# Start-up synchronisation and share of the TensorEngine row gather in the layer-1 graph aggregation block

A Trainium2 kernel in raw Bass, reviewed for correctness before it was run.

## The reference

~~~python
import numpy as np
import jax
import jax.numpy as jnp
def _softmax(x, axis=-1):
    return jax.nn.softmax(x, axis=axis)
def _gelu(x):
    return jax.nn.gelu(x, approximate=True)
def _silu(x):
    return jax.nn.silu(x)
def _sigmoid(x):
    return jax.nn.sigmoid(x)
def _layernorm(x, axis=-1, eps=1e-05):
    m = jnp.mean(x, axis=axis, keepdims=True)
    v = jnp.var(x, axis=axis, keepdims=True)
    return (x - m) / jnp.sqrt(v + eps)
def _scatter_add(tgt, idx, src, axis=0):
    return tgt.at[idx].add(src)
def _segment_sum(src, seg, n):
    return jax.ops.segment_sum(src, seg, n)
kernel_name = 'mk_gnn_ffn_d2_gnn_r32_44c3b0'
def setup_inputs(seed: int=0):
    np.random.seed(seed)
    _w = jnp.asarray
    def _rec_inputs():
        import jax
        import jax.numpy as jnp
        _gk = jax.random.key(seed)
        x = -0.0003713 + 1 * jax.random.normal(jax.random.fold_in(_gk, 1), (3125, 256), jnp.float32)
        _s = jax.random.randint(jax.random.fold_in(_gk, 2), (25000,), 0, 3125, jnp.int32)
        _d = jax.random.randint(jax.random.fold_in(_gk, 3), (25000,), 0, 3125, jnp.int32)
        _loop = jnp.arange(3125, dtype=jnp.int32)
        src = jnp.concatenate([_s, _d, _loop])
        dst = jnp.concatenate([_d, _s, _loop])
        _o = jnp.argsort(dst, stable=True)
        src = src[_o]
        dst = dst[_o]
        edge_attr_64 = 0.000279952 + 1.00013 * jax.random.normal(jax.random.fold_in(_gk, 12), (53125, 64), jnp.float32)
        return (x, src, dst, edge_attr_64)
    x, src, dst, edge_attr_64 = _rec_inputs()
    def _L0_gnn_setup():
        import jax, jax.numpy as jnp
        import numpy as np
        N_NODES = 50000
        N_EDGES = 10000
        HIDDEN = 256
        EDGE_DIM = 64
        NUM_HEADS = 8
        HEAD_DIM = HIDDEN // NUM_HEADS
        key = jax.random.key(seed)
        ks = jax.random.split(key, 9)
        s = HIDDEN ** (-0.5)
        return {'x': jax.random.normal(ks[0], (N_NODES, HIDDEN), dtype=jnp.float32), 'edge_index': jax.random.randint(ks[1], (2, N_EDGES), 0, N_NODES, dtype=jnp.int64), 'edge_attr': jax.random.normal(ks[2], (N_EDGES, EDGE_DIM), dtype=jnp.float32), 'Wq': jax.random.normal(ks[3], (HIDDEN, HIDDEN), dtype=jnp.float32) * s, 'Wk': jax.random.normal(ks[4], (HIDDEN, HIDDEN), dtype=jnp.float32) * s, 'Wv': jax.random.normal(ks[5], (HIDDEN, HIDDEN), dtype=jnp.float32) * s, 'We': jax.random.normal(ks[6], (EDGE_DIM, NUM_HEADS), dtype=jnp.float32) * EDGE_DIM ** (-0.5), 'Wo': jax.random.normal(ks[7], (HIDDEN, HIDDEN), dtype=jnp.float32) * s, 'bo': jnp.zeros((HIDDEN,), dtype=jnp.float32)}
    _L0_gnn_all = _L0_gnn_setup()
    _L0_gnn_in = {k: v for k, v in _L0_gnn_all.items() if k in ('Wq', 'Wk', 'Wv', 'We', 'Wo', 'bo')}
    del _L0_gnn_all
    def _L0_ffn_setup():
        import jax, jax.numpy as jnp
        import numpy as np
        C = 256
        HID = 1024
        E = 8
        TEMP = 1.0
        key = jax.random.key(seed)
        ks = jax.random.split(key, 7)
        x = jax.random.normal(ks[0], (8, 512, C), dtype=jnp.float32)
        W1 = jax.random.normal(ks[1], (C, HID), dtype=jnp.float32) * 0.02
        b1 = jnp.zeros((HID,), dtype=jnp.float32)
        Wg = jax.random.normal(ks[2], (HID, E), dtype=jnp.float32) * 0.02
        bg = jnp.zeros((E,), dtype=jnp.float32)
        Wd = jax.random.normal(ks[3], (E, HID, C), dtype=jnp.float32) * 0.02
        bd = jnp.zeros((E, C), dtype=jnp.float32)
        return {'x': x, 'W1': W1, 'b1': b1, 'Wg': Wg, 'bg': bg, 'Wd': Wd, 'bd': bd}
    _L0_ffn_all = _L0_ffn_setup()
    _L0_ffn_in = {k: v for k, v in _L0_ffn_all.items() if k in ('W1', 'b1', 'Wg', 'bg', 'Wd', 'bd')}
    del _L0_ffn_all
    def _L1_gnn_setup():
        import jax, jax.numpy as jnp
        import numpy as np
        N_NODES = 25000
        N_EDGES = 12500
        D = 256
        key = jax.random.key(seed)
        k1, k2, k3, k4, k5 = jax.random.split(key, 5)
        feat = jax.random.normal(k1, (N_NODES, D), dtype=jnp.float32)
        src = jax.random.randint(k2, (N_EDGES,), 0, N_NODES, dtype=jnp.int32)
        dst = jax.random.randint(k3, (N_EDGES,), 0, N_NODES, dtype=jnp.int32)
        a = float(np.sqrt(6.0 / (D + D)))
        W1 = jax.random.uniform(k4, (D, D), minval=-a, maxval=a, dtype=jnp.float32)
        W2 = jax.random.uniform(k5, (D, D), minval=-a, maxval=a, dtype=jnp.float32)
        b = jnp.zeros((D,), dtype=jnp.float32)
        return {'feat': feat, 'W1': W1, 'W2': W2, 'b': b, 'src': src, 'dst': dst}
    _L1_gnn_all = _L1_gnn_setup()
    _L1_gnn_in = {k: v for k, v in _L1_gnn_all.items() if k in ('W1', 'W2', 'b')}
    del _L1_gnn_all
    def _L1_ffn_setup():
        import jax, jax.numpy as jnp
        import numpy as np
        TOP_K = 2
        LN_EPS = 1e-05
        key = jax.random.key(seed)
        ks = jax.random.split(key, 8)
        B, S, D, E, H = (16, 1024, 256, 8, 1024)
        x = jax.random.normal(ks[0], (B, S, D), dtype=jnp.float32)
        Wr = jax.random.normal(ks[1], (D, E), dtype=jnp.float32) * 0.1
        br = jnp.zeros((E,), dtype=jnp.float32)
        ln_g = jnp.ones((E, D), dtype=jnp.float32)
        ln_b = jnp.zeros((E, D), dtype=jnp.float32)
        W1 = jax.random.normal(ks[2], (E, D, H), dtype=jnp.float32) * (1.0 / np.sqrt(D))
        b1 = jnp.zeros((E, H), dtype=jnp.float32)
        W2 = jax.random.normal(ks[3], (E, H, D), dtype=jnp.float32) * (1.0 / np.sqrt(H))
        b2 = jnp.zeros((E, D), dtype=jnp.float32)
        return {'x': x, 'Wr': Wr, 'br': br, 'ln_g': ln_g, 'ln_b': ln_b, 'W1': W1, 'b1': b1, 'W2': W2, 'b2': b2}
    _L1_ffn_all = _L1_ffn_setup()
    _L1_ffn_in = {k: v for k, v in _L1_ffn_all.items() if k in ('Wr', 'br', 'ln_g', 'ln_b', 'W1', 'b1', 'W2', 'b2')}
    del _L1_ffn_all
    return {'x': x, 'src': src, 'dst': dst, 'edge_attr_64': edge_attr_64, 'L0_gnn_Wq': _L0_gnn_in['Wq'], 'L0_gnn_Wk': _L0_gnn_in['Wk'], 'L0_gnn_Wv': _L0_gnn_in['Wv'], 'L0_gnn_We': _L0_gnn_in['We'], 'L0_gnn_Wo': _L0_gnn_in['Wo'], 'L0_gnn_bo': _L0_gnn_in['bo'], 'L0_ffn_W1': _L0_ffn_in['W1'], 'L0_ffn_b1': _L0_ffn_in['b1'], 'L0_ffn_Wg': _L0_ffn_in['Wg'], 'L0_ffn_bg': _L0_ffn_in['bg'], 'L0_ffn_Wd': _L0_ffn_in['Wd'], 'L0_ffn_bd': _L0_ffn_in['bd'], 'L1_gnn_W1': _L1_gnn_in['W1'], 'L1_gnn_W2': _L1_gnn_in['W2'], 'L1_gnn_b': _L1_gnn_in['b'], 'L1_ffn_Wr': _L1_ffn_in['Wr'], 'L1_ffn_br': _L1_ffn_in['br'], 'L1_ffn_ln_g': _L1_ffn_in['ln_g'], 'L1_ffn_ln_b': _L1_ffn_in['ln_b'], 'L1_ffn_W1': _L1_ffn_in['W1'], 'L1_ffn_b1': _L1_ffn_in['b1'], 'L1_ffn_W2': _L1_ffn_in['W2'], 'L1_ffn_b2': _L1_ffn_in['b2']}
def reference(x, src, dst, edge_attr_64, L0_gnn_Wq, L0_gnn_Wk, L0_gnn_Wv, L0_gnn_We, L0_gnn_Wo, L0_gnn_bo, L0_ffn_W1, L0_ffn_b1, L0_ffn_Wg, L0_ffn_bg, L0_ffn_Wd, L0_ffn_bd, L1_gnn_W1, L1_gnn_W2, L1_gnn_b, L1_ffn_Wr, L1_ffn_br, L1_ffn_ln_g, L1_ffn_ln_b, L1_ffn_W1, L1_ffn_b1, L1_ffn_W2, L1_ffn_b2):
    import jax
    import jax.numpy as jnp
    def _L0_gnn_ref(x, edge_index, edge_attr, Wq, Wk, Wv, We, Wo, bo):
        import jax, jax.numpy as jnp
        import numpy as np
        N_NODES = 50000
        N_EDGES = 10000
        HIDDEN = 256
        EDGE_DIM = 64
        NUM_HEADS = 8
        HEAD_DIM = HIDDEN // NUM_HEADS
        N = x.shape[0]
        Q = (x @ Wq).reshape(N, NUM_HEADS, HEAD_DIM)
        K = (x @ Wk).reshape(N, NUM_HEADS, HEAD_DIM)
        V = (x @ Wv).reshape(N, NUM_HEADS, HEAD_DIM)
        src, tgt = (edge_index[0], edge_index[1])
        Q_src = Q[src]
        K_tgt = K[tgt]
        V_tgt = V[tgt]
        scale = jnp.float32(HEAD_DIM ** (-0.5))
        score = (Q_src * K_tgt).sum(axis=-1) * scale + edge_attr @ We
        m = jax.ops.segment_max(score, tgt, num_segments=N)
        ex = jnp.exp(score - m[tgt])
        den = jax.ops.segment_sum(ex, tgt, num_segments=N)
        attn = ex / den[tgt]
        agg = jax.ops.segment_sum(attn[:, :, None] * V_tgt, tgt, num_segments=N)
        out = agg.reshape(N, HIDDEN) @ Wo + bo
        return out
    def _L0_ffn_ref(x, W1, b1, Wg, bg, Wd, bd):
        import jax, jax.numpy as jnp
        import numpy as np
        C = 256
        HID = 1024
        E = 8
        TEMP = 1.0
        orig_shape = x.shape
        xf = x.reshape(-1, orig_shape[-1])
        H = jax.nn.gelu(xf @ W1 + b1, approximate=False)
        probs = jax.nn.softmax((H @ Wg + bg) / TEMP, axis=-1)
        assign = jnp.argmax(probs, axis=-1)
        out = jnp.zeros_like(xf)
        for e in range(Wd.shape[0]):
            y = H @ Wd[e] + bd[e]
            sel = (assign == e)[:, None]
            out = out + jnp.where(sel, probs[:, e:e + 1] * y, 0.0)
        return out.reshape(orig_shape)
    def _L1_gnn_ref(feat, W1, W2, b, src, dst):
        import jax, jax.numpy as jnp
        import numpy as np
        N_NODES = 25000
        N_EDGES = 12500
        D = 256
        n = feat.shape[0]
        ones = jnp.ones(src.shape[0], dtype=feat.dtype)
        out_deg = jnp.maximum(jax.ops.segment_sum(ones, src, num_segments=n), 1.0)
        in_cnt = jax.ops.segment_sum(ones, dst, num_segments=n)
        t1 = feat @ W1
        msg = t1[src] + feat[src] * feat[dst] @ W2
        scale = jnp.sqrt(out_deg[src]) * jnp.sqrt(out_deg[dst])
        msg = msg / scale[:, None]
        agg = jax.ops.segment_sum(msg, dst, num_segments=n)
        embed = jnp.where(in_cnt[:, None] > 0, t1 + agg, jnp.zeros_like(t1))
        embed = embed + b
        embed = jax.nn.leaky_relu(embed, negative_slope=0.01)
        norm = jnp.linalg.norm(embed, axis=1, keepdims=True)
        embed = embed / jnp.maximum(norm, 1e-12)
        return embed
    def _L1_ffn_ref(x, Wr, br, ln_g, ln_b, W1, b1, W2, b2):
        import jax, jax.numpy as jnp
        import numpy as np
        TOP_K = 2
        LN_EPS = 1e-05
        B, S, D = x.shape
        N = B * S
        xt = x.reshape(N, D)
        logits = xt @ Wr + br
        probs = jax.nn.softmax(logits, axis=-1)
        top_p, top_idx = jax.lax.top_k(probs, TOP_K)
        weights = top_p / top_p.sum(axis=-1, keepdims=True)
        mu = xt.mean(axis=-1, keepdims=True)
        var = ((xt - mu) ** 2).mean(axis=-1, keepdims=True)
        xn = (xt - mu) * jax.lax.rsqrt(var + LN_EPS)
        xe = xn[None, :, :] * ln_g[:, None, :] + ln_b[:, None, :]
        h = jax.nn.gelu(jnp.einsum('end,edh->enh', xe, W1) + b1[:, None, :], approximate=False)
        y = jnp.einsum('enh,ehd->end', h, W2) + b2[:, None, :]
        y_tok = jnp.transpose(y, (1, 0, 2))
        sel = jnp.take_along_axis(y_tok, top_idx[:, :, None], axis=1)
        out = (weights[:, :, None] * sel).sum(axis=1)
        return out.reshape(B, S, D)
    edge_index = jnp.stack([src, dst])
    x = x + _L0_gnn_ref(_layernorm(x, axis=-1), edge_index, edge_attr_64, L0_gnn_Wq, L0_gnn_Wk, L0_gnn_Wv, L0_gnn_We, L0_gnn_Wo, L0_gnn_bo)
    x = x + _L0_ffn_ref(_layernorm(x, axis=-1)[None], L0_ffn_W1, L0_ffn_b1, L0_ffn_Wg, L0_ffn_bg, L0_ffn_Wd, L0_ffn_bd)[0]
    x = x + _L1_gnn_ref(_layernorm(x, axis=-1), L1_gnn_W1, L1_gnn_W2, L1_gnn_b, src, dst)
    x = x + _L1_ffn_ref(_layernorm(x, axis=-1)[None], L1_ffn_Wr, L1_ffn_br, L1_ffn_ln_g, L1_ffn_ln_b, L1_ffn_W1, L1_ffn_b1, L1_ffn_W2, L1_ffn_b2)[0]
    return x
_drawn_inputs = setup_inputs
def setup_inputs(seed=0):
    import zlib
    import numpy as np
    out = dict(_drawn_inputs(seed))
    spreads = {'L0_gnn_bo': (0.0, 0.1),
     'L0_ffn_b1': (0.0, 0.369),
     'L0_ffn_bg': (0.0, 0.288),
     'L0_ffn_bd': (0.0, 0.361),
     'L1_gnn_b': (0.0, 0.534),
     'L1_ffn_br': (0.0, 0.1),
     'L1_ffn_ln_g': (1.0, 0.2),
     'L1_ffn_ln_b': (0.0, 0.1),
     'L1_ffn_b1': (0.0, 0.1),
     'L1_ffn_b2': (0.0, 0.1)}
    factors = {'edge_attr_64': 8.0, 'L0_gnn_Wq': 8.0, 'L0_gnn_Wk': 8.0, 'L0_gnn_We': 8.0}
    for name, (base, spread) in spreads.items():
        noise = np.random.default_rng([zlib.crc32(name.encode()), seed]).standard_normal(out[name].shape)
        drawn = base * np.exp(spread * noise) if base else spread * noise
        out[name] = jnp.asarray(drawn.astype(out[name].dtype))
    for name, factor in factors.items():
        out[name] = (out[name] * factor).astype(out[name].dtype)
    return out
~~~

## The kernel before

This version passed the check below.

Parts that the change does not touch are left out, as marked.

~~~python
from contextlib import ExitStack
import concourse.bass as bass
from concourse import mybir
F32 = mybir.dt.float32
BF16 = mybir.dt.bfloat16
I32 = mybir.dt.int32
ALU = mybir.AluOpType
ACT = mybir.ActivationFunctionType
AX = mybir.AxisListType
N_NODES, D = 3125, 256
N_EDGES, ED = 53125, 64
H, DH = 8, 32
X, C = 8, 1024
P = 125
T = N_NODES // P
G = 5
NG = T // G
E = 128
J = 420
PADS = E * J - N_EDGES
FULL = N_EDGES // J
REST = N_EDGES - FULL * J
ET = 127
GI = 4
GQ = 8
NK = J // G
EITER = NK // GI
AHEAD = 1
BW = 8
R = 42
CB = -(-(R - 1 + ET) // R)
CD = CB // 2
KB = -(-N_NODES // R) + CB - 1
KD, KC = D // 128, C // 128
S = 128
# ... lines 36 to 39 left out
BIG = 1.5e38
MAGIC = 1.5 * 2.0 ** 23
LN_EPS = 1e-5
HALVES = ((0, 112), (112, P))
def previous_use(u, n, per):
    return u - n if u >= n else max(v for v in range(per) if v % n == u % n) - per
class Order:
    def __init__(self, sem):
# ... lines 48 to 57 left out
def build(nc, x, src, dst, edge_attr_64, L0_gnn_Wq, L0_gnn_Wk, L0_gnn_Wv, L0_gnn_We, L0_gnn_Wo, L0_gnn_bo,
# ... lines 59 to 61 left out
    def sb(ctx, name, shape, dt=F32):
        return ctx.enter_context(nc.sbuf_tensor(name, shape, dt))
    def sb_high(ctx, name, shape, dt=F32):
        return ctx.enter_context(nc.sbuf_tensor(name, shape, dt, side="right"))
    def ps(ctx, name, shape, dt=F32):
        return ctx.enter_context(nc.psum_tensor(name, shape, dt))
    def sem(name):
        return top.enter_context(nc.semaphore(name))
    def dram(name, shape, dt=F32):
        return nc.dram_tensor(name, shape, dt, kind="Internal").ap()
    def rows_of_tiles(a):
        return a.rearrange("(t p) d -> p t d", p=P)
    with top:
        q_rows = dram("q_rows", [N_NODES, D])
# ... lines 76 to 128 left out
        GATHER = 16 * G
# ... lines 130 to 138 left out
        def normalise(v, src_tile, dst_tile):
# ... lines 140 to 149 left out
            for u in range(G):
                last = nc.vector.tensor_scalar(dst_tile(u), src_tile(u), mean_var[:, u, 0:1], rstd[:, u:u + 1],
                                               ALU.subtract, ALU.mult)
            return last
        def turn_tiles(pe, psum, tiles):
            for n in range(G * KD):
                u, k = n // KD, n % KD
                last = nc.tensor.transpose(psum[:, n // 4, (n % 4) * P:(n % 4 + 1) * P],
                                           tiles[:, u, k * 128:(k + 1) * 128], ident[0:P, 0:P])
            return last
        def fetch_turned(tT, psum):
            for b in range(3):
                n = min(4, G * KD - 4 * b)
                last = nc.scalar.activation(tT[:, 4 * b:4 * b + n, :].rearrange("p n c -> p (n c)"),
                                            psum[:, b, 0:n * P], ACT.Copy)
            return last
        sems0 = []
        def sem0(name):
            sems0.append(nc.alloc_semaphore(name=name))
            return sems0[-1]
        s_dst, s_src, s_srcp, s_x0, s_w0, s_par, s_zero, s_pad = (sem0(n) for n in (
            "dst_loaded", "src_loaded", "src_by_partition", "x0_loaded", "qk_w_loaded", "par_loaded", "zeros_made", "pads_made"))
# ... lines 172 to 185 left out
        def sem1(name):
            sems1.append(nc.alloc_semaphore(name=name))
            return sems1[-1]
        s_got = [sem(f"rows{g}_gathered") for g in range(GQ)]
        qr_ctx = ExitStack()
        qr = sb_high(qr_ctx, "qr", [E, GQ, G, D])
        with ExitStack() as st:
# ... lines 193 to 338 left out
            def _(act):
                for n, (a, r) in enumerate(((L1_ffn_b1, "e (c f) -> (e c) f"), (L1_ffn_ln_g, "e (c f) -> (e c) f"),
                                            (L1_ffn_ln_b, "e (c f) -> (e c) f"), (L0_ffn_b1, "(c f) -> c f"))):
                    act.dma_start(par[0:par_rows[n], n, :], a.rearrange(r, f=128)).then_inc(s_par, 16)
# ... lines 343 to 351 left out
                act.wait_ge(s_par_turned, 1)
                for n, (a, b) in enumerate(((0, KC), (KC, KC + KD), (KC + KD, KC + 2 * KD))):
                    nc.scalar.activation(exp_par[:, :, a:b], psP[:, par_at[n]:par_at[n] + par_rows[n]]
                                         .rearrange("p (e c) -> p e c", e=X), ACT.Copy)
# ... lines 356 to 411 left out
            def _(pe):
# ... lines 413 to 417 left out
                def product(t, bank, at):
                    for k in range(KD):
                        last = nc.tensor.matmul(psQ[0:P, bank, 0:D], nT[:, t * KD + k, :], w_qk[:, k, at:at + D],
                                                start=(k == 0), stop=(k == KD - 1))
                    return last
                def query(t):
                    pe.wait_ge(s_q0e, t + 1)
# ... lines 425 to 600 left out
        with ExitStack() as st:
# ... lines 602 to 625 left out
            K_GROUPS = (0, 1, 2, 3, 4)
            K_ENDS = [min(KB, g * G * ET // R + CB) for g in K_GROUPS[1:]] + [KB]
            K_SLOT = (0, 1, 0, 1)
            BANKS = ((0, 2), (2, 4), (4, G))
            CH = 112
            CHUNKS = [(a, min(a + CH, J)) for a in range(0, J, CH)]
            turned = sb(st, "dots_turned", [CH, len(CHUNKS) - 1, H, ET])
            turned_last = qr[:].rearrange("p g u d -> p (g u d)")[:, 0:H * ET].rearrange("p (h q) -> p h q", h=H)
            TURNS = tuple((-(-b // G) // GI + 1, c) for c, (a, b) in enumerate(CHUNKS[:-1]))
            HEADS = ((0, 3), (3, 6), (6, H))
# ... lines 636 to 641 left out
            def _(sp):
# ... lines 643 to 676 left out
                with sp.Fori(last_i + 1, EITER) as i:
                    for g in range(GI):
                        load_ea(i, g, False)
                        load_locals(i, g)
                sp.wait_ge(s_dk, len(HEADS) * len(TURNS))
                for c, (a, b) in enumerate(CHUNKS[:-1]):
                    sp.dma_start(dot_rows[:, a * ET:b * ET].rearrange("h (t q) -> t h q", q=ET), turned[:, c]).then_inc(s_dst1, 16)
                a, b = CHUNKS[-1]
                for part in range(2):
                    heads = slice(part * H // 2, (part + 1) * H // 2)
                    sp.wait_ge(s_dk, len(HEADS) * len(TURNS) + part + 1)
                    sp.dma_start(dot_rows[heads, a * ET:b * ET].rearrange("h (t q) -> t h q", q=ET), turned_last[0:b - a, heads, :])\
                      .then_inc(s_dst1, 16)
                sp.wait_ge(s_dst1, 16 * (len(CHUNKS) + 1))
            @block.gpsimd
            def _(pool):
# ... lines 693 to 702 left out
            def _(act):
# ... lines 704 to 722 left out
                def groups(i, chunk):
                    for g in range(GI):
# ... lines 725 to 730 left out
                        act.sem_inc(carrier, 1)
                        if chunk is not None and g < len(HEADS):
                            a, b = HEADS[g]
                            nc.scalar.activation(turned[:, chunk, a:b, :].rearrange("t h q -> t (h q)"),
# ... lines 735 to 752 left out
            def _(pe):
# ... lines 754 to 758 left out
                def named_bases(i, g):
                    return nc.values_load_multi_w_load_instructions(
                        base_i[0:1, bass.ds(i * GI * BW + g * BW, G)], engines=[mybir.EngineType.PE], min_val=0, max_val=KB - CB,
                        skip_runtime_bounds_check_because="a base is a rank below N_NODES, rounded down to its row of R ranks")[1]
# ... lines 763 to 769 left out
                def expand(i, g, first, first_turn):
# ... lines 771 to 774 left out
                    elif g == 0:
                        pe.wait_ge(s_kp[GI], 48)
                    for m, (a, b) in enumerate(BANKS):
                        pe.wait_ge(s_kfree, (i * GI + g) * 3 + m + 1)
                        for u in range(a, b):
# ... lines 780 to 785 left out
                def edge_scores(i, g, chunk):
                    pe.wait_ge(s_eae, i * GI + g + 1 + GI)
                    pe.wait_ge(s_esk, i * GI + previous_use(g, 2, GI) + 1 + GI)
                    for n in range(3):
                        w = min(128, G * ED - n * 128)
                        last = nc.tensor.matmul(psS[:, g % 2, n * 2 * H:n * 2 * H + w // ED * H],
                                                eaT[0:w, g, n * E:(n + 1) * E], we2[0:w, 0:w // ED * H],
                                                start=True, stop=True)
                    if chunk is not None and g < len(HEADS):
                        a, b = CHUNKS[chunk]
                        pe.wait_ge(s_free, -(-b // G))
                        for n, h in enumerate(range(*HEADS[g])):
                            last = nc.tensor.transpose(psS[0:CH, g % 2, G * H + n * ET:G * H + (n + 1) * ET], dots[0:ET, h, a:b],
                                                       ident[0:ET, 0:ET])
# ... lines 800 to 838 left out
            def _(v):
# ... lines 840 to 862 left out
                for n in range(NK):
# ... lines 864 to 870 left out
                    v.wait_ge(s_got[n % GQ], G * 16 * (n // GQ + 1))
                    for m, (a, b) in enumerate(BANKS):
                        v.wait_ge(s_kx, n * 3 + m + 1)
                        nc.vector.tensor_tensor(row[:, a:b].rearrange("p u d -> p (u d)"), row[:, a:b].rearrange("p u d -> p (u d)"),
# ... lines 875 to 882 left out
        for s in sems0:
            nc.release_semaphore(s)
# ... lines 885 to 901 left out
        with ExitStack() as st:
# ... lines 903 to 928 left out
            TAIL, HEAD, FIRST, LAST = range(4)
            EARLY_V = 20
# ... lines 931 to 1071 left out
        for s in sems1:
            nc.release_semaphore(s)
        sems2 = []
        def sem2(name):
            sems2.append(nc.alloc_semaphore(name=name))
            return sems2[-1]
        s_agg, s_trA, s_tA, s_trB, s_tB, s_o3, s_n3, s_hturn, s_h3, s_ge3, s_lg3, s_lg3e = (sem2(n) for n in (
            "agg_ready", "agg_turned", "aggT_ready", "n3_turned", "n3T_ready", "o3_done", "n3_ready", "hidden_turned",
# ... lines 1080 to 1088 left out
        HALF = (313, 312)
        EARLY = 5
# ... lines 1091 to 1094 left out
        with ExitStack() as st:
# ... lines 1096 to 1109 left out
            def hidden_half(j):
                u, at = j // 2, j % 2 * 512
                return (h_near[:, u] if u < 3 else h_far[:, u - 3])[:, at:at + 512]
            @block.sync
            def _(sp):
# ... lines 1115 to 1236 left out
            def _(pe):
# ... lines 1238 to 1295 left out
                def fold_logits(i):
                    pe.wait_ge(s_lg3e, 2 * i + 2)
                    for t in range(i * G, (i + 1) * G):
                        last = nc.tensor.matmul(psT[0:P, 2, D + t * X:D + (t + 1) * X], logitsT[:, t * P:(t + 1) * P], fold[:],
                                                start=True, stop=True)
                    return last
                pe.wait_ge(s_w3, 64)
                pe.wait_ge(s_fold, 1)
# ... lines 1304 to 1325 left out
        def route(name, picks, n_blocks, unit, done, ahead):
# ... lines 1327 to 1333 left out
            with ExitStack() as st:
# ... lines 1335 to 1470 left out
                def _(v):
# ... lines 1472 to 1516 left out
                    for k in range(picks):
# ... lines 1518 to 1521 left out
                        link(nc.vector.tensor_tensor(named[:, k, :, 1, :], in_block[:, k], over_n(t_num, k, n_blocks), ALU.mult))
                        n = T if k < picks - 1 else len(by_dve)
                        if n:
                            link(nc.vector.tensor_tensor(in_slot[:, k, 0:n], at_f[:, k, 0:n].unsqueeze(2).to_broadcast([P, n, S]),
# ... lines 1526 to 1547 left out
        FINISH_LINKS = 17
        def experts(name, n_blocks, tok, s_tok, total, s_base, W1, W2, b2, own_w1):
# ... lines 1550 to 1557 left out
            with ExitStack() as st:
# ... lines 1559 to 1580 left out
                def _(sp):
                    def expert_of(at):
                        return sp.value_load(block_e[0:1, at], min_val=0, max_val=X - 1)
                    def load_w1(b, s, at):
                        if own_w1:
# ... lines 1586 to 1670 left out
                def _(pe):
# ... lines 1672 to 1689 left out
                    def experts_of(at):
                        if not own_w1:
                            return (None, None)
                        return nc.values_load_multi_w_load_instructions(
                            block_w[0:1, at], engines=[mybir.EngineType.PE], min_val=0, max_val=(X - 1) * KC,
                            skip_runtime_bounds_check_because="a block's expert is held below the number of experts")[1]
# ... lines 1696 to 1808 left out
        for s in sems2:
            nc.release_semaphore(s)
        def first_experts(n_blocks):
# ... lines 1812 to 1821 left out
            UNITS = S // U0
            with ExitStack() as st:
# ... lines 1824 to 1854 left out
                        nc.gpsimd.indirect_dma_start(out=yr[:, b % 4, 0:D + 2], out_offset=None, in_=base0,
                                                     in_offset=bass.IndirectOffsetOnAxis(ap=from_i[:, b:b + 1], axis=0))\
                          .then_inc(s_xb[b % 4], 16)
                    def store_pairs(b):
                        pool.wait_ge(s_yg, b + 1)
                        if b:
                            pool.wait_ge(s_yst[(b - 1) % 4], 16 * ((b - 1) // 4 + 1))
                        nc.gpsimd.indirect_dma_start(out=pair_rows, out_offset=bass.IndirectOffsetOnAxis(ap=to_i[:, b:b + 1], axis=0),
                                                     in_=yr[:, b % 4, :], in_offset=None).then_inc(s_yst[b % 4], 16)
                    pool.wait_ge(s_tok[0], 64 * NG)
                    load_rows(0)
                    load_rows(1)
                    pool.wait_ge(s_base[0], 32 * NG + 16)
                    load_base(0)
                    load_base(1)
                    load_rows(2)
                    load_rows(3)
                    load_base(2)
                    load_base(3)
                    load_rows(4)
                    load_rows(5)
                    for t in range(turns):
                        b = t * 2
                        store_pairs(b)
                        if b + 6 < n_blocks:
                            load_rows(b + 6)
                        store_pairs(b + 1)
                        if b + 4 < n_blocks:
                            load_base(b + 4)
                        if b + 7 < n_blocks:
                            load_rows(b + 7)
                        if b + 5 < n_blocks:
                            load_base(b + 5)
                    for q in range(4):
                        pool.wait_ge(s_yst[q], 16 * (n_blocks // 4))
                @block.scalar
                def _(act):
                    act.wait_ge(s_w2f, 16 * X)
                    act.sem_inc(s_y, 2)
                    with act.Fori(0, turns) as t:
                        for s in range(2):
                            first = act.value_load(block_w[0:1, bass.ds(t * 4 + s * 2 + 1, 1)], min_val=0, max_val=(X - 1) * KC)
                            act.wait_ge(s_tr, t * 2 + s + 3)
                            for n in range(2):
                                last = nc.scalar.activation(hT[s][:, n * 4:(n + 1) * 4, :].rearrange("p k c -> p (k c)"),
                                                            psT[:, s, n * 512:(n + 1) * 512], ACT.Copy)
                            last.then_inc(s_hT, 1)
                            act.wait_ge(s_y, t * 2 + s + 1)
                            nc.scalar.activation(w2_half[s], w2_first[:, bass.ds(first, KC), :], ACT.Copy).then_inc(s_w2h, 1)
                @block.tensor
                def _(pe):
                    def turn(t, s):
                        pe.wait_ge(s_rows0[s], (t + 1) * 16)
                        for m in range(KC):
                            last = nc.tensor.transpose(psT[:, s, m * 128:(m + 1) * 128], hr[s][:, m * 128:(m + 1) * 128], ident[:])
                        last.then_inc(s_tr, 1)
                    def experts_of(at):
                        return nc.values_load_multi_w_load_instructions(
                            block_w[0:1, at], engines=[mybir.EngineType.PE], min_val=0, max_val=(X - 1) * KC,
                            skip_runtime_bounds_check_because="a block's expert is held below the number of experts")[1]
                    def output(t, s, first):
                        b = t * 2 + s
                        pe.wait_ge(s_hT, b + 1)
                        pe.wait_ge(s_ye, b + 1)
                        pe.wait_ge(s_w2h, b + 1)
                        for m in range(KC):
                            nc.tensor.matmul(psY[0:U0, s, 0:D], hT[s][:, m, 0:U0],
                                             w2_first[:, bass.ds(first + m, 1), :].rearrange("p a d -> p (a d)"),
                                             start=(m == 0), stop=(m == KC - 1))
                            last = nc.tensor.matmul(psY[U0:S, s, 0:D], hT[s][:, m, U0:S], w2_half[s][:, m, :],
                                                    start=(m == 0), stop=(m == KC - 1))
                        last.then_inc(s_y, 1)
                    pe.sem_inc(s_tr, 2)
                    keep_busy(psY[:, 1, 0:128], 22)
                    turn(0, 0)
                    turn(0, 1)
                    pe.wait_ge(s_w2f, 16 * X)
                    with pe.Fori(0, turns - 1) as t:
                        first = experts_of(bass.ds(t * 4, 4))
                        output(t, 0, first[0])
                        turn(t + 1, 0)
                        output(t, 1, first[2])
                        turn(t + 1, 1)
                    first = experts_of(slice(n_blocks * 2 - 4, n_blocks * 2))
                    output(turns - 1, 0, first[0])
                    output(turns - 1, 1, first[2])
                @block.vector
                def _(v):
                    link = lambda ins: dve_order.link(v, ins)
                    def finish_pair(t):
                        for s in range(2):
                            b, q = t * 2 + s, (t * 2 + s) % 4
                            rows = yr[:, q, 0:D]
                            v.wait_ge(s_b2[s], 16 * UNITS * (t + 1))
                            v.wait_ge(s_y, b + 3)
                            link(nc.vector.tensor_tensor(y_own[:, s], psY[:, s, 0:D], b2r[s][:], ALU.add))
                            v.sem_inc(s_ye, 1)
                            v.wait_ge(s_xb[q], 16 * (b // 4 + 1))
                            link(nc.vector.scalar_tensor_tensor(rows, y_own[:, s], yr[:, q, D + 1:D + 2], rows, ALU.mult, ALU.add))
                            link(nc.vector.bn_stats(y_stats[:, s], rows))
                            link(nc.vector.bn_aggr(y_mean[:, s], y_stats[:, s]))
                        at = t * 2 % 4
                        link(nc.vector.tensor_scalar(y_root[:, 0], y_mean[:, :, 1], LN_EPS, None, ALU.add))
                        inverse_root(v, y_root[:, 1], y_root[:, 0], y_root[:, 2])
                        link(nc.vector.tensor_tensor(y_root[:, 1], y_root[:, 1], yr[:, at:at + 2, D], ALU.mult))
                        for s in range(2):
                            nc.vector.tensor_scalar(yr[:, at + s, D:2 * D], yr[:, at + s, 0:D], y_mean[:, s, 0:1], y_root[:, 1, s:s + 1],
                                                    ALU.subtract, ALU.mult).then_inc(s_yg, 1)
                    v.sem_inc(s_ye, 2)
                    nc.vector.tensor_scalar(f_at[:], src_i[:], 2.0, 1.0, ALU.mult, ALU.add)
                    for t in range(turns):
                        if t:
                            v.wait_ge(s_yg, 2 * t)
                        finish_pair(t)
        first_experts(NB0)
        w2f_ctx.close()
        s_sum = [sem(f"sums{n}_loaded") for n in range(NG)]
        f_rows = pair_rows.rearrange("n (a d) -> (n a) d", a=2)
        s_free7, s_acc, s_kept7, s_accst = (sem(n) for n in ("rows7_free", "sums7_ready", "sums7_kept", "sums7_stored"))
        s_got7 = [sem(f"rows7_{g}_gathered") for g in range(GI)]
        NP = 48
        PG = tuple(7 + (2 * i + 1) * (NK - 8) // (2 * NP) for i in range(NP))
        AT = 3
        CR = 4
        MOMENTS = 24
        NORMS = MOMENTS + T + 1
        PIECES = [(i, u, min(u + 2, G)) for i in range(NG) for u in range(0, G, 2)]
        s_chunk = [sem(f"f_chunk{n}_loaded") for n in range(AT)]
        s_hi7, s_rest7, s_mid7, s_lo7 = (sem(n) for n in ("f_high", "f_rest", "f_middle", "f_low"))
        s_cols7, s_colb, s_named7 = sem("sources_float"), sem("sources_wide"), sem("sources_on_all")
        s_oh7, s_pe7, s_pek7 = sem("onehots7_made"), sem("rows7_by_pe"), sem("rows7_by_pe_kept")
        carry_row = sb(top, "carry_row", [E, D])
        with ExitStack() as st:
            acc = sb(st, "acc7", [E, GI, G, D])
            fr = sb(st, "fr", [E, GI, G, D])
            chunk = sb(st, "f_chunk", [P, AT, G, D])
            f_part = sb(st, "f_part", [P, 3, T, D], BF16)
            mv6 = sb(st, "mv6", [P, T, 2])
            var6 = logits[:].rearrange("p t e -> p (t e)")[:, 0:T]
            inv_dev6 = sb(st, "inv_dev6", [P, T])
            stats6 = sb(st, "stats6", [P, 6])
            cols7 = dst_f[:, 0:NK]
            col_wide = sb(st, "col_wide", [E, CR, P])
            onehot = sb(st, "onehot7", [P, 2, T, E], BF16)
            psA = ps(st, "psA7", [128, 2, 3 * 512])
            psP = ps(st, "psP7", [128, 2, 512])
            block = st.enter_context(nc.Block(no_gpsimd_drain=True))
            def sums(n, u):
                return psA[:, n % 2, u * D:(u + 1) * D]
            def by_pe(n, u):
                return u == G - 1 and n in PG
            def piece(m):
                i, a, b = PIECES[m]
                return (chunk[:, i % AT, a:b, :].rearrange("p u d -> p (u d)"), psP[0:P, m % 2, 0:(b - a) * D],
                        [f_part[:, c, i * G + a:i * G + b, :].rearrange("p u d -> p (u d)") for c in range(3)])
            @block.gpsimd
            def _(pool):
                for n in range(NK):
                    if n >= GI:
                        pool.wait_ge(s_free7, n - GI + 1)
                    for u in range(G):
                        if by_pe(n, u):
                            continue
                        nc.gpsimd.indirect_dma_start(out=fr[:, n % GI, u, :], out_offset=None, in_=f_rows,
                                                     in_offset=bass.IndirectOffsetOnAxis(ap=f_at[:, n * G + u:n * G + u + 1], axis=0))\
                          .then_inc(s_got7[n % GI], 16)
            @block.tensor
            def _(pe):
                def name_sources(k):
                    pe.wait_ge(s_colb, k + 1)
                    if k >= 2:
                        pe.wait_ge(s_pek7, k - 1)
                    nc.tensor.matmul(psP[0:P, k % 2, D:D + E], col_wide[:, k % CR, :], ident[:], start=True, stop=True)\
                      .then_inc(s_named7, 1)
                pe.wait_ge(s_lo7, len(PIECES))
                name_sources(0)
                for k in range(NP):
                    pe.wait_ge(s_oh7, k + 1)
                    for t in range(T):
                        for c in range(3):
                            last = nc.tensor.matmul(psP[:, k % 2, 0:D], onehot[:, k % 2, t, :], f_part[:, c, t, :],
                                                    start=(t == 0 and c == 0), stop=(t == T - 1 and c == 2))
                        if t == T // 4 and k + 1 < NP:
                            name_sources(k + 1)
                    last.then_inc(s_pe7, 1)
            @block.vector
            def _(v):
                link = lambda ins: dve_order.link(v, ins)
                def rest(m):
                    _, whole, part = piece(m)
                    v.wait_ge(s_hi7, m + 1)
                    link(nc.vector.tensor_tensor(whole, whole, part[0], ALU.subtract))
                    v.sem_inc(s_rest7, 1)
                def low_part(m):
                    _, whole, part = piece(m)
                    v.wait_ge(s_mid7, m + 1)
                    nc.vector.tensor_tensor(part[2], whole, part[1], ALU.subtract).then_inc(s_lo7, 1)
                def one_hots(k):
                    v.wait_ge(s_named7, k + 1)
                    nc.vector.tensor_tensor(onehot[:, k % 2], psP[0:P, k % 2, D:D + E].unsqueeze(1).to_broadcast([P, T, E]),
                                            node_f[:].unsqueeze(2).to_broadcast([P, T, E]), ALU.is_equal).then_inc(s_oh7, 1)
                def add(n):
                    v.wait_ge(s_got7[n % GI], sum(16 for m in range(n % GI, n + 1, GI) for u in range(G) if not by_pe(m, u)))
                    if n >= 2:
                        v.wait_ge(s_kept7, n - 1)
                    for u in range(G):
                        prev = sums(n, u - 1) if u else sums(n + 1, G - 1)
                        if by_pe(n, u):
                            v.wait_ge(s_pek7, PG.index(n) + 1)
                        link(nc.vector.scalar_tensor_tensor(sums(n, u), prev, same[:, n * G + u:n * G + u + 1],
                                                            fr[:, n % GI, u, :], ALU.mult, ALU.add))
                        if u == 0:
                            v.sem_inc(s_acc, 1)
                    v.sem_inc(s_free7, 1)
                nc.vector.tensor_copy(cols7[:], src_i[:, G - 1::G]).then_inc(s_cols7, 1)
                link(nc.vector.tensor_tensor(rsq_deg[:], rsq_deg[:], has_in[:], ALU.mult))
                link(nc.vector.memset(sums(1, G - 1), 0.0))
                n = 0
                for m in range(len(PIECES)):
                    rest(m)
                    if m:
                        low_part(m - 1)
                    if m % 5 == 4 and m < 10:
                        add(n)
                        n += 1
                low_part(len(PIECES) - 1)
                for n in range(n, NK):
                    if n + 2 in PG:
                        one_hots(PG.index(n + 2))
                    add(n)
                    if MOMENTS <= n < MOMENTS + T:
                        t = n - MOMENTS
                        if t % G == 0:
                            v.wait_ge(s_sum[t // G], 32)
                            v.sem_inc(carrier, 1)
                        link(nc.vector.bn_stats(stats6[:], x_sb[:, t, :]))
                        link(nc.vector.bn_aggr(mv6[:, t, :], stats6[:]))
                    if n == MOMENTS + T:
                        link(nc.vector.tensor_scalar(var6, mv6[:, :, 1], LN_EPS, None, ALU.add))
                        inverse_root(v, inv_dev6[:], var6, root_t[:, 0:T])
                        link(nc.vector.tensor_tensor(inv_dev6[:], inv_dev6[:], has_in[:], ALU.mult))
                    if NORMS <= n < NORMS + T:
                        t = n - NORMS
                        nc.vector.tensor_scalar(n_sb[:, t, :], x_sb[:, t, :], mv6[:, t, 0:1], inv_dev6[:, t:t + 1],
                                                ALU.subtract, ALU.mult)
                v.sem_inc(s_acc, 1)
            @block.scalar
            def _(act):
                def high_part(m):
                    rows, whole, part = piece(m)
                    i = PIECES[m][0]
                    act.wait_ge(s_chunk[i % AT], 32 * (i // AT + 1))
                    nc.scalar.activation(part[0], rows, ACT.Copy)
                    if m >= 2:
                        act.wait_ge(s_lo7, m - 1)
                    nc.scalar.activation(whole, rows, ACT.Copy).then_inc(s_hi7, 1)
                def middle_part(m):
                    _, whole, part = piece(m)
                    act.wait_ge(s_rest7, m + 1)
                    nc.scalar.activation(part[1], whole, ACT.Copy).then_inc(s_mid7, 1)
                def widen(k):
                    if k >= CR:
                        act.wait_ge(s_named7, k - CR + 1)
                    nc.scalar.activation(col_wide[:, k % CR, :], cols7[:, PG[k]:PG[k] + 1].to_broadcast([E, P]), ACT.Copy).then_inc(s_colb, 1)
                act.wait_ge(s_cols7, 1)
                for k in range(3):
                    widen(k)
                for m in range(len(PIECES)):
                    high_part(m)
                    if m:
                        middle_part(m - 1)
                middle_part(len(PIECES) - 1)
                for n in range(NK):
                    if n + 1 in PG:
                        k = PG.index(n + 1)
                        if k + 3 < NP:
                            widen(k + 3)
                        act.wait_ge(s_pe7, k + 1)
                        act.wait_ge(s_free7, n + 1 - GI + 1)
                        nc.scalar.activation(fr[:, (n + 1) % GI, G - 1, :], psP[:, k % 2, 0:D], ACT.Copy).then_inc(s_pek7, 1)
                    if n >= GI:
                        act.wait_ge(s_accst, 16 * (n - GI + 1))
                    act.wait_ge(s_acc, n + 2)
                    nc.scalar.activation(acc[:, n % GI].rearrange("p u d -> p (u d)"), psA[:, n % 2, 0:G * D], ACT.Copy)\
                      .then_inc(s_kept7, 1)
                nc.scalar.activation(carry_row[:], sums(NK - 1, G - 1), ACT.Copy)
            @block.sync
            def _(sp):
                to = run_rows.rearrange("(p j) d -> p j d", p=E)
                per = len(PIECES) // NG
                for i in range(NG):
                    if i >= AT:
                        sp.wait_ge(s_hi7, (i - AT + 1) * per)
                    for a, b in HALVES:
                        sp.dma_start(chunk[a:b, i % AT], rows_of_tiles(pair_rows[0:N_NODES, D:2 * D])[a:b, i * G:(i + 1) * G, :])\
                          .then_inc(s_chunk[i % AT], 16)
                for n in range(NK):
                    if n >= MOMENTS // 2 and n % 2 == 0 and (n - MOMENTS // 2) // 2 < NG:
                        i = (n - MOMENTS // 2) // 2
                        for a, b in HALVES:
# ... lines 2155 to 2175 left out
        with ExitStack() as st:
# ... lines 2177 to 2201 left out
            PAIRS = ((0, 2), (2, 4), (4, G))
# ... lines 2203 to 2231 left out
            def _(v):
                link = lambda ins: dve_order.link(v, ins)
                def join(i):
                    v.wait_ge(s_group[i], 2 * GATHER)
                    for m, (a, b) in enumerate(PAIRS):
                        n = i * 3 + m
                        v.wait_ge(s_carried, n + 1)
# ... lines 2239 to 2248 left out
                def embedding(i):
                    v.wait_ge(s_e8, i + 1)
                    for m, (a, b) in enumerate(PAIRS):
                        nc.vector.tensor_tensor(gr[:, i * G + a:i * G + b, :],
                                                psO[0:P, m, 0:(b - a) * D].rearrange("p (u d) -> p u d", d=D),
# ... lines 2254 to 2284 left out
                def tiles_of(part):
                    return slice(part[0] * G, (part[-1] + 1) * G)
                def top_two(n, part):
                    at = tiles_of(part)
# ... lines 2289 to 2339 left out
                v.wait_ge(s_br, 16)
                for n, part in enumerate(TOPS8):
                    top_two(n, part)
            @block.scalar
# ... lines 2344 to 2419 left out
            def _(pe):
                def carry(i):
                    for m, (a, b) in enumerate(PAIRS):
                        n = i * 3 + m
                        if n >= 2:
# ... lines 2425 to 2434 left out
                def products(i, tiles):
                    pe.wait_ge(s_t8, i * 2 + 2)
                    for u in tiles:
                        if i and u % 2 == 0:
                            pe.wait_ge(s_ef, (i - 1) * 3 + u // 2 + 1)
                        for n, (tt, w) in enumerate(((tS, wg1), (tQ, wg2))):
                            for k in range(KD):
                                last = nc.tensor.matmul(psO[0:P, u // 2, u % 2 * D:(u % 2 + 1) * D], tt[i % 2][:, u * KD + k, :], w[:, k, :],
# ... lines 2443 to 2501 left out
_INS = ['x', 'src', 'dst', 'edge_attr_64', 'L0_gnn_Wq', 'L0_gnn_Wk', 'L0_gnn_Wv', 'L0_gnn_We', 'L0_gnn_Wo', 'L0_gnn_bo',
        'L0_ffn_W1', 'L0_ffn_b1', 'L0_ffn_Wg', 'L0_ffn_bg', 'L0_ffn_Wd', 'L0_ffn_bd', 'L1_gnn_W1', 'L1_gnn_W2', 'L1_gnn_b',
        'L1_ffn_Wr', 'L1_ffn_br', 'L1_ffn_ln_g', 'L1_ffn_ln_b', 'L1_ffn_W1', 'L1_ffn_b1', 'L1_ffn_W2', 'L1_ffn_b2']
def kernel(**inputs):
# ... lines 2506 to 2511 left out
    for name in _INS:
        a = _np.ascontiguousarray(inputs[name])
        arrays[f"in_{name}_dram"] = a
        args.append(nc.dram_tensor(f"in_{name}_dram", a.shape, _mybir.dt.from_np(a.dtype), kind="ExternalInput").ap())
    args.append(nc.dram_tensor("out_0_dram", (N_NODES, D), F32, kind="ExternalOutput").ap())
    build(nc, *args)
    r = _run(nc, [arrays], core_ids=[0])
    return r.results[0]["out_0_dram"]
~~~

## The change

The TensorEngine replaces part of the indirect row gathers by multiplying one-hot matrices with the node features, which are split into three bf16 parts. The change raises the number of groups served this way from 48 to 54, to take more descriptors off the GpSimd queue. It also replaces the single wait for all 15 split pieces by a wait per tile in the first product. The TensorEngine can then broadcast the first source ids and begin multiplying while later pieces are still being split.

~~~diff
--- before.py
+++ after.py
@@ -1971,9 +1971,9 @@
         s_sum = [sem(f"sums{n}_loaded") for n in range(NG)]
         f_rows = pair_rows.rearrange("n (a d) -> (n a) d", a=2)
         s_free7, s_acc, s_kept7, s_accst = (sem(n) for n in ("rows7_free", "sums7_ready", "sums7_kept", "sums7_stored"))
         s_got7 = [sem(f"rows7_{g}_gathered") for g in range(GI)]
-        NP = 48
+        NP = 54
         PG = tuple(7 + (2 * i + 1) * (NK - 8) // (2 * NP) for i in range(NP))
         AT = 3
         CR = 4
         MOMENTS = 24
@@ -2002,8 +2002,10 @@
             def sums(n, u):
                 return psA[:, n % 2, u * D:(u + 1) * D]
             def by_pe(n, u):
                 return u == G - 1 and n in PG
+            def piece_of(t):
+                return next(m for m, (i, a, b) in enumerate(PIECES) if i * G + a <= t < i * G + b)
             def piece(m):
                 i, a, b = PIECES[m]
                 return (chunk[:, i % AT, a:b, :].rearrange("p u d -> p (u d)"), psP[0:P, m % 2, 0:(b - a) * D],
                         [f_part[:, c, i * G + a:i * G + b, :].rearrange("p u d -> p (u d)") for c in range(3)])
@@ -2025,13 +2027,14 @@
                     if k >= 2:
                         pe.wait_ge(s_pek7, k - 1)
                     nc.tensor.matmul(psP[0:P, k % 2, D:D + E], col_wide[:, k % CR, :], ident[:], start=True, stop=True)\
                       .then_inc(s_named7, 1)
-                pe.wait_ge(s_lo7, len(PIECES))
                 name_sources(0)
                 for k in range(NP):
                     pe.wait_ge(s_oh7, k + 1)
                     for t in range(T):
+                        if k == 0:
+                            pe.wait_ge(s_lo7, piece_of(t) + 1)
                         for c in range(3):
                             last = nc.tensor.matmul(psP[:, k % 2, 0:D], onehot[:, k % 2, t, :], f_part[:, c, t, :],
                                                     start=(t == 0 and c == 0), stop=(t == T - 1 and c == 2))
                         if t == T // 4 and k + 1 < NP:
~~~

## The check

The check is the build for the chip, then a run in the instruction-level simulator with its race detector on. The run must end, and the outputs must be finite and agree with the reference within bounds. The ways it can end:

A. it passes
B. a data race: two accesses to the same memory (SBUF, PSUM or DRAM) that nothing orders, a PSUM bank conflict among them
C. a semaphore race: a wait that different increments can meet, or an increment or clear that is not ordered with a wait and can change what the wait sees
D. deadlock or hang: instructions wait on each other for ever, whether the build finds the cycle, the simulator stops, or the run times out
E. NaN or inf turns up in an output or on the way
F. wrong values: finite, but they differ from the reference by more than the check allows
G. a read of memory that was never written or still holds another tile's data, or an access out of bounds
H. the build refuses the kernel: no space, an operand or instruction that the hardware rules do not allow, or a check of the builder such as low-precision accumulation
I. the chip stops the program with an error

## The review, before the run

**Counts for NP = 54.** `NK` = 420 / 5 = 84, and `PG[i]` = 7 + (2i+1)·76 // 108.
- The step is about 1.41, so the entries are distinct. They run from 7 to 82, below `NK`.
- Two consecutive entries may differ by 1, but `PG[k+1] - PG[k-1]` is always at least 2.
- `one_hots(k+1)` runs at n = `PG[k+1]-2`. It needs `name_sources(k+1)`, which waits for `s_pek7 >= k`, the ScalarE copy of product k-1.
- That copy needs VectorE to have begun `add(PG[k-1]-1)`, which is at most `add(PG[k+1]-3)` and so already issued. No cycle.
- GpSimd and `add` both use `by_pe`, so the `s_got7` totals follow the new `PG`.
- `widen(k+3)` waits for `s_named7 >= k`. The four `col_wide` slots hold.

**Steady state of `psP` and `onehot`.** `name_sources(k)` for k >= 2 waits for `s_pek7 >= k-1`, so the bank's previous product has been copied out. `one_hots(k)` overwrites `onehot[:, k % 2]` only after `s_named7 >= k+1`. That matmul follows every product matmul of k-2 on TensorE. Safe.

**Per-tile waits on `f_part`.** `PIECES` has 15 entries, three per group of five tiles.
- `piece_of(t)` covers t = 0..24, and tile 24 waits for `s_lo7 >= 15`.
- The high and middle parts are ordered before the low part through `s_hi7`, `s_rest7` and `s_mid7`. The feature operand is safe.
- The waits gain little. `s_oh7 >= 1` comes from `one_hots(0)` at n = 5, which VectorE issues after the whole piece loop.

**`psP` during the split: the place of least trust.** `psP` is also the fp32 scratch of the split: `piece(m)` returns `psP[0:P, m % 2, 0:(b - a) * D]`. For a two-tile piece this is columns 0..511, the whole bank. `name_sources(0)` writes `psP[0:P, 0, D:D+E]`, columns 256..383 of bank 0. The deleted `pe.wait_ge(s_lo7, len(PIECES))` was what kept these two uses apart.

- After the change, `name_sources(0)` waits only for `s_colb >= 1`; its `s_pek7` wait is skipped for k < 2.
- `s_colb` is raised by `widen(0)`, which ScalarE runs before `high_part(0)`.
- ScalarE's first split writes, `nc.scalar.activation(whole, rows, ACT.Copy)`, wait for `s_chunk` and, from m = 2, for `s_lo7`. Neither depends on TensorE.
- ScalarE's first `s_named7` wait is in `widen(4)`, after all the pieces.
- VectorE's `rest(0)` and `low_part(0)` also touch bank 0 without any edge from the matmul.

So the TensorE write and the ScalarE write of piece 0 (then 4, 6, 10 and 12) hit the same bytes of bank 0 with no ordering either way. The Trainium skill's PSUM page says that two engines on one bank and quadrant at once collide, so even disjoint columns would need a semaphore here.

Without a race detector the values would still be wrong. In the likely timing the matmul lands first, and the even two-tile pieces overwrite the ids. Piece 14 has one tile and covers only columns 0..255, so `one_hots(0)` would compare node numbers with the residue of piece 12. The one-hots would be almost all zero and the rows for group `PG[0]` = 7 would be lost. If the matmul landed later, it would corrupt a split in progress.

`name_sources(1)`, in bank 1, comes after `s_oh7 >= 1` and so after the piece loop. Only k = 0 is exposed.

**Other checks.** Matmul shapes and start/stop flags are unchanged, and no new buffer is allocated. `onehot` and `f_part` do not depend on `NP`. No wait is left without its increment, so a hang is unlikely.

The unordered accesses should be reported before the comparison of outputs.

A 2%, B 91%, C 1%, D 1%, E 1%, F 3%, G 0.5%, H 0.3%, I 0.2%

Forecast: B.

## The result

The version failed with a data race.

~~~text
PsumBankConflict: PSUM bank conflict (core 0): Activation WRITE(psP7) and the earlier PE WRITE(psP7) both use PSUM bank 6, partitions 0-31, and nothing orders them: the earlier instruction is PE instruction #4377 and engine Activation is only synchronized with PE instructions through #4376. Two engines may not access one 2048-byte PSUM bank within the same 32-partition quadrant at the same time, reads included and whether or not their bytes overlap (here partitions 0-124 on PE and 0-124 on Activation): the bank is one single-ported RAM per partition and the hardware does not arbitrate. On trn2 the NEFF runs to completion and NRT reports TRAINIUM_NC_ERROR_TYPE_PSUM_COLLISION (NRT_EXEC_COMPLETED_WITH_ERR, code 1004), a colliding read can return corrupted data and a colliding Activation or DVE write is mostly dropped; measured for every pairing of a PE write, an Activation read or write and a DVE read or write in one block, clean across quadrants and across banks. Order the two with a semaphore wait, or put them on different banks. (neuron-cc's scheduler fences such pairs, in a pass concourse does not run; Tile serializes the accesses to each PSUM bank.)
Prior Instruction I-17657 :  PE Matmult wait:S[sources_wide]>=1 out=[dt.float32@psP7_set+256:[[1024, 125], [1, 128]]] in=[dt.float32@ident_set:[[128, 128], [1, 128]], dt.float32@col_wide_set:[[500, 128], [1, 125]]] start_tensor_calc=True stop_tensor_calc=True tile_size=(128, 128) tile_position=(0, 0)  update:S[sources_on_all]++1
Current Instruction I-23548 : ACT Activation out=[dt.float32@psP7_set:[[1024, 125], [1, 512]]] in=[dt.float32@f_chunk_set:[[3840, 125], [1, 512]], 0, 1, 0] func=ActivationFunctionType.Copy  update:S[f_high]++1
~~~

## The repair

A later version passed the same check. Against the failing version:

~~~diff
--- before.py
+++ after.py
@@ -1966,19 +1966,19 @@
                         if t:
                             v.wait_ge(s_yg, 2 * t)
                         finish_pair(t)
         first_experts(NB0)
         w2f_ctx.close()
         s_sum = [sem(f"sums{n}_loaded") for n in range(NG)]
         f_rows = pair_rows.rearrange("n (a d) -> (n a) d", a=2)
         s_free7, s_acc, s_kept7, s_accst = (sem(n) for n in ("rows7_free", "sums7_ready", "sums7_kept", "sums7_stored"))
         s_got7 = [sem(f"rows7_{g}_gathered") for g in range(GI)]
-        NP = 54
+        NP = 52
         PG = tuple(7 + (2 * i + 1) * (NK - 8) // (2 * NP) for i in range(NP))
         AT = 3
         CR = 4
         MOMENTS = 24
         NORMS = MOMENTS + T + 1
         PIECES = [(i, u, min(u + 2, G)) for i in range(NG) for u in range(0, G, 2)]
         s_chunk = [sem(f"f_chunk{n}_loaded") for n in range(AT)]
         s_hi7, s_rest7, s_mid7, s_lo7 = (sem(n) for n in ("f_high", "f_rest", "f_middle", "f_low"))
         s_cols7, s_colb, s_named7 = sem("sources_float"), sem("sources_wide"), sem("sources_on_all")
@@ -1997,20 +1997,18 @@
             col_wide = sb(st, "col_wide", [E, CR, P])
             onehot = sb(st, "onehot7", [P, 2, T, E], BF16)
             psA = ps(st, "psA7", [128, 2, 3 * 512])
             psP = ps(st, "psP7", [128, 2, 512])
             block = st.enter_context(nc.Block(no_gpsimd_drain=True))
             def sums(n, u):
                 return psA[:, n % 2, u * D:(u + 1) * D]
             def by_pe(n, u):
                 return u == G - 1 and n in PG
-            def piece_of(t):
-                return next(m for m, (i, a, b) in enumerate(PIECES) if i * G + a <= t < i * G + b)
             def piece(m):
                 i, a, b = PIECES[m]
                 return (chunk[:, i % AT, a:b, :].rearrange("p u d -> p (u d)"), psP[0:P, m % 2, 0:(b - a) * D],
                         [f_part[:, c, i * G + a:i * G + b, :].rearrange("p u d -> p (u d)") for c in range(3)])
             @block.gpsimd
             def _(pool):
                 for n in range(NK):
                     if n >= GI:
                         pool.wait_ge(s_free7, n - GI + 1)
@@ -2022,24 +2020,23 @@
                           .then_inc(s_got7[n % GI], 16)
             @block.tensor
             def _(pe):
                 def name_sources(k):
                     pe.wait_ge(s_colb, k + 1)
                     if k >= 2:
                         pe.wait_ge(s_pek7, k - 1)
                     nc.tensor.matmul(psP[0:P, k % 2, D:D + E], col_wide[:, k % CR, :], ident[:], start=True, stop=True)\
                       .then_inc(s_named7, 1)
+                pe.wait_ge(s_lo7, len(PIECES))
                 name_sources(0)
                 for k in range(NP):
                     pe.wait_ge(s_oh7, k + 1)
                     for t in range(T):
-                        if k == 0:
-                            pe.wait_ge(s_lo7, piece_of(t) + 1)
                         for c in range(3):
                             last = nc.tensor.matmul(psP[:, k % 2, 0:D], onehot[:, k % 2, t, :], f_part[:, c, t, :],
                                                     start=(t == 0 and c == 0), stop=(t == T - 1 and c == 2))
                         if t == T // 4 and k + 1 < NP:
                             name_sources(k + 1)
                     last.then_inc(s_pe7, 1)
             @block.vector
             def _(v):
                 link = lambda ins: dve_order.link(v, ins)
~~~

## Which parts matter

Each of these was run through the same check:

- only the part of the repair at lines 1975 to 1975 (from `NP = 54`) of the failing version: failed with a data race, as before
- only the part of the repair at lines 2031 to 2031 (from `name_sources(0)`) of the failing version: passed the check
- only the part of the repair at lines 2035 to 2036 (from `if k == 0:`) of the failing version: failed with a data race, as before

## Why

**The fault.** `psP` serves two purposes. It is the fp32 scratch of the split: `piece(m)` returns `psP[0:P, m % 2, 0:(b - a) * D]`. It is also where TensorE broadcasts source ids and forms its products. The deleted line `pe.wait_ge(s_lo7, len(PIECES))` was the only edge that put TensorE's first use after the split.

Without it, `name_sources(0)` has one wait, `pe.wait_ge(s_colb, k + 1)` with k = 0. The `s_pek7` wait is skipped because k < 2. ScalarE raises `s_colb` in `widen(0)`, which stands before `high_part(0)` in ScalarE's program. From then on both engines are free to run:

- TensorE writes `psP[0:P, 0, D:D+E]`, columns 256 to 383 of `psP` bank 0.
- ScalarE runs `nc.scalar.activation(whole, rows, ACT.Copy)`. For m = 0 its only wait is on `s_chunk`, which the DMA raises.

**Reading the message.** `psA` takes 2 × 3 × 512 fp32, six banks, so `psP` is banks 6 and 7.

The PE instruction waits for `sources_wide` >= 1, writes at `psP7_set+256` and reads slot 0 of `col_wide`. That is `name_sources(0)`.

The Activation instruction reads `f_chunk` from offset 0, so its piece has a = 0 and i % 3 = 0. That leaves i = 0 (m = 0) and i = 3 (m = 9). Piece 9 would write bank 1, at offset 512. The printed output starts at offset 0, so this is piece 0.

ScalarE is synchronised with PE only through #4376, and the matmul is #4377. Here even the bytes overlap: piece 0 covers columns 0 to 511.

**What repairs it.** Putting `pe.wait_ge(s_lo7, len(PIECES))` back before `name_sources(0)` passed the check alone, with `NP = 54` and the per-tile waits still in place.

There are 15 pieces. `low_part` is the last reader of a piece's scratch. It follows ScalarE's and VectorE's other uses of that piece through `s_hi7`, `s_rest7` and `s_mid7`. So `s_lo7` at 15 means that every split access to both banks is over. This supplies the missing order, so it is a cure and does not merely silence the check.

**What has nothing to do with it.** `NP = 52` alone failed as before. Removing `if k == 0:` and its wait alone also failed as before. The removed `piece_of` is only the helper of those waits.

The per-tile waits guarded `f_part`, not `psP`. They come after `name_sources(0)` in TensorE's program, so they could not have helped. They could also save no time: they stand behind `s_oh7` >= 1, which VectorE raises in `one_hots(0)` at n = 5, after `low_part(len(PIECES) - 1)`.

**Not settled.** No run shows what the outputs would have been without the detector. The runs also do not show why the later version uses 52, since 54 passed with the wait restored.

## On a chip

Yes, harm is possible: the tool message and the Trainium skill's PSUM page both say that a TensorE write and a ScalarE access to one bank and quadrant at the same time raise a collision (status 1004) and that the ScalarE write is mostly dropped. Even if the two miss each other in time, the code lets the split overwrite the broadcast ids in columns 256 to 383, or the ids overwrite a split in progress. No chip run is shown.

## The review in hindsight

The review named the instruction pair the tool reported: `name_sources(0)` against ScalarE's `whole` write of piece 0, in `psP` bank 0.

The deciding step was to ask what else the deleted wait protected. It seemed to concern only `f_part`, which the new per-tile waits cover. Reading `piece(m)` showed that `whole` lies in `psP`, and listing the waits left to `name_sources(0)` showed only `s_colb`.

One consequence was stated too broadly. "the rows for group `PG[0]` = 7 would be lost" should say only the rows of its last slot, because `by_pe` holds only for `u == G - 1`. Saying that the waits "gain little" was also mild: by the order on VectorE, all the `s_lo7` increments come before `s_oh7` reaches 1.

## What to carry to other kernels

When a wait is removed or split into finer ones, list every buffer it ordered, not only the operand named in its semaphore. Here `s_lo7` guarded both `f_part` and the PSUM scratch shared with the first broadcast. Pay special attention to the first trips, where a steady-state wait is skipped (`if k >= 2`), because one start-up wait may be the only edge there. For PSUM, compare by bank and quadrant across engines, since disjoint columns do not make two unordered accesses safe.
